# A change to a kernel

A Trainium2 kernel in raw Bass. Each change is traced through the code before it is run; then its result is given, and at the end why.

## The inputs

The reference program's inputs, by name, type and shape:

~~~text
x: float32 [12500, 32]
src: int32 [400000]
dst: int32 [400000]
edge_attr_16: float32 [400000, 16]
edge_attr_32: float32 [400000, 32]
L0_gnn_w1a: float32 [48, 96]
L0_gnn_b1a: float32 [96]
L0_gnn_w1b: float32 [96, 96]
L0_gnn_b1b: float32 [96]
L0_gnn_w2a: float32 [128, 48]
L0_gnn_b2a: float32 [48]
L0_gnn_w2b: float32 [48, 32]
L0_gnn_b2b: float32 [32]
L1_gnn_eps: float32 [1]
~~~

## The kernel

This version passes the check below. Parts that the changes do not touch are left out, as marked.

~~~python
from collections import namedtuple
from contextlib import ExitStack
import concourse.bass as bass
from concourse import mybir
P = 128
WINDOW = 48
WINDOW_SHARE_BITS = 16
WINDOW_SHARE = -(-(1 << WINDOW_SHARE_BITS) // WINDOW)
TILES = 5
CHUNK = TILES * P
SLOTS = 5
ROW_PAD = SLOTS
# ... lines 13 to 24 left out
Pick = namedtuple("Pick", "slot tile row place")
# ... lines 26 to 37 left out
def step_on(turn, steps):
    return Turn(turn.half, turn.offset + steps)
# ... lines 40 to 46 left out
def since(homes, n):
    count = len(homes)
    for back in range(1, count + 1):
        if homes[(n - back) % count] == homes[n]:
            return back
def gnn_kernel(nc, x, src_cols, src_picks, dst_cols, dst_rows, edge16, edge32, w1a, b1a, w1b_t, b1b,
# ... lines 53 to 62 left out
    ITERS = CHUNKS // SLOTS
# ... lines 64 to 76 left out
    AHEAD = 3
# ... lines 78 to 103 left out
    with ExitStack() as ctx:
# ... lines 105 to 160 left out
        bank = [ctx.enter_context(nc.psum_tensor(f"bank{k}", [P, PSUM_COLS], F32)) for k in range(8)]
# ... lines 162 to 201 left out
        def rows_of_batch(picks, b):
            rows = [pick.row for pick in picks if pick.slot in BATCH_SLOTS[b]]
# ... lines 204 to 253 left out
        def segments(blocks):
            for j in range(PIECES):
                piece = piece_blocks(j)
                first, last = max(piece.start, blocks.start), min(piece.stop, blocks.stop)
                if first < last:
                    yield j, slice(first - piece.start, last - piece.start), slice(first - blocks.start, last - blocks.start)
# ... lines 260 to 271 left out
        def subtract_high(engine, blocks, high, p):
            for j, of_piece, of_step in segments(blocks):
                whole_blocks = slice(blocks.start + of_step.start, blocks.start + of_step.stop)
                last = engine.tensor_tensor(piece_of(part_low, j)[:, :, of_piece].rearrange("p f b -> p b f"),
                                            hidden[0:NP, whole_blocks, :], high[:, of_step, :], ALU.subtract)
            last.then_inc(p["split"], 1)
        def copy_high(blocks, high, p):
            for j, of_piece, of_step in segments(blocks):
                last = nc.scalar.copy(piece_of(part_high, j)[:, :, of_piece].rearrange("p f b -> p b f"),
                                      high[:, of_step, :])
            last.then_inc(p["high_copied"], 1)
# ... lines 283 to 575 left out
        def sum_near_windows(layer, scope):
# ... lines 577 to 579 left out
            multiplied = sem("multiplied") if layer == 0 else None
# ... lines 581 to 583 left out
            rectified = sem(f"rectified{layer}")
# ... lines 585 to 588 left out
            PICKS = [len(some) for some in picks]
            ROUND = sum(PICKS)
# ... lines 591 to 598 left out
            picks_copied = sem("picks_copied") if layer == 0 else None
# ... lines 600 to 644 left out
            def batch_hot(b, parity):
                first = PIECES * P * sum(pick.slot < BATCH_SLOTS[b][0] for pick in picks[1])
                rows = rows_of_batch(picks[parity], b)
                return owner_hot[0:NP, first:first + PIECES * P * (rows.stop - rows.start)]
            def pick_hot(pick, j, parity):
                b = BATCH_OF_SLOT[pick.slot]
                hots = batch_hot(b, parity).rearrange("p (j s e) -> p j s e", j=PIECES, e=P)
                return hots[:, j, pick.row - rows_of_batch(picks[parity], b).start, :]
            if layer == 0:
                LOOK, SELECT = 3, 3
                edge_home = [k % 3 for k in range(SLOTS)]
                pick_home = [5 + n % 2 for n in range(ROUND)]
                wide_home = [0, 1, 2, 0, 1] * 2
            else:
                LOOK, SELECT = 2, 1
# ... lines 660 to 671 left out
            placed_home = [n % 2 for n in range(ROUND)]
# ... lines 673 to 676 left out
            def picks_of(k, turn):
                return [n for n, pick in enumerate(picks[odd(turn)]) if pick.slot == k]
            def tiles_in(k, parity):
                return TILES - sum(pick.slot == k for pick in picks[parity])
            def picks_before(turn):
                return before(turn, *PICKS)
            def chunks_before(turn):
                return before(turn, SLOTS, SLOTS)
# ... lines 685 to 688 left out
            def picks_ahead(k, turn):
                if layer == 0:
                    return sum(pick.slot < k - 1 for pick in picks[odd(turn)]) - (k == 0)
                return sum(pick.slot < k for pick in picks[odd(turn)])
            def at(turn, k):
                return step_on(turn, k // SLOTS), k % SLOTS
# ... lines 695 to 711 left out
            FIRST, BEFORE_LAST, LAST = Turn(0, 0), Turn(0, ITERS - 2), Turn(0, ITERS - 1)
            HALVES = (ITERS - 1) // 2
            with nc.Block(no_gpsimd_drain=True) as block:
# ... lines 715 to 735 left out
                        sp.wait_ge(owners_out, ROWS_MOVED)
                        load_owners(0, owner_in, owners_in[0][0])
                    else:
                        sp.wait_ge(hidden_read, 1)
                        load_owners(1, owners_of(Turn(0, 1)), owners_in[1][1])
                    if layer == 0:
                        sp.dma_start(destinations[:, :, :], dst_cols).then_inc(destinations_in, 16)
                        exchange_bounds()
                        sp.dma_start(eps_col[:, :], eps.partition_broadcast(P)).then_inc(late_weights_in, 16)
                        sp.dma_start(bias_self[:, :], b2a.partition_broadcast(P)).then_inc(late_weights_in, 16)
                        for j in range(2):
                            sp.dma_start(w_out[j * R_PAD:j * R_PAD + H2, j, :], w2b).then_inc(late_weights_in, 16)
                            sp.dma_start(w_out[j * R_PAD + H2:j * R_PAD + H2C, j, :],
                                         b2b.unsqueeze(0)).then_inc(late_weights_in, 16)
                    if layer == 0:
                        with sp.Fori(0, ITERS - 1) as i:
                            sp.wait_ge(squares_up, NBATCHES * i + NBATCHES)
                            load_owners(i + 1, owner_in, owners_in[0][0])
                    else:
                        def load_second_next(turn):
                            i = number(turn)
                            sp.wait_ge(squares_up, NBATCHES * i + NBATCHES)
                            load_owners(i + 2, owners_of(turn), owners_in[1][odd(turn)])
                        with sp.Fori(0, HALVES - 1) as half:
                            load_second_next(Turn(half, 0))
                            load_second_next(Turn(half, 1))
                        load_second_next(Turn(0, ITERS - 3))
                    if layer:
                        for part in range(OUT_PARTS):
                            sp.wait_ge(joined, (part + 1) * BATCHES // OUT_PARTS)
                            move_rows(sp, lambda rows: out_view[rows, out_blocks(part), :],
                                      lambda rows: nodes[rows, out_blocks(part), :], stored)
                        sp.wait_ge(stored, ROWS_MOVED * OUT_PARTS)
                @block.gpsimd
                def _(pool):
                    def gathers(k, turn, first=False):
                        if layer == 0:
                            pool.wait_ge(rectified, chunks_before(turn) + (k + 1))
                        elif not first:
                            pool.wait_ge(added, chunks_before(turn) + (k + 1))
                        if not first:
                            if k == 0:
                                pool.wait_ge(indexed, number(turn))
                            pool.wait_ge(pieces_summed, picks_before(turn) + (ROUND + picks_ahead(k, turn)))
                        pool.sem_inc(opened, 1)
                        for t in range(tiles_in(k, odd(turn))):
                            if t == tiles_in(k, odd(turn)) // 2 and not first:
                                pool.wait_ge(halves_summed, picks_before(turn) + (picks_ahead(k, turn) + 1))
                                pool.sem_inc(opened, 1)
                            pool.indirect_dma_start(
                                gathered_rows(k, row)[:, t, :], None, table,
                                bass.IndirectOffsetOnAxis(ap=index(k, odd(turn))[:, t:t + 1], axis=0)
                            ).then_inc(gather_in[k], 16)
                    for k in range(SLOTS):
                        gathers(k, FIRST, first=True)
                    with pool.Fori(0, HALVES) as half:
                        count_ahead(pool, half)
                        for offset in (1, 2):
                            for k in range(SLOTS):
                                gathers(k, Turn(half, offset))
                    if layer:
                        pool.wait_ge(summed, SLOTS * ITERS + SLOTS)
                        for q in range(BATCHES):
                            if by_pool(q):
                                line_up(nc.gpsimd.tensor_copy, pool, q, lined_by_pool)
                @block.tensor
                def _(pe):
                    def sum_pieces(n, turn, early=False):
                        pick, home = picks[odd(turn)][n], place_in_round(n, turn)
                        if n == picks_of(BATCH_SLOTS[BATCH_OF_SLOT[pick.slot]][0], turn)[0]:
                            pe.wait_ge(owners_hot[BATCH_OF_SLOT[pick.slot]], number(turn) + 1)
                        if early or layer and since(pick_home, home) < 6:
                            pe.wait_ge(pieces_placed, picks_before(turn) + (n + ROUND + 1 - since(pick_home, home)))
                        for m, (j, part) in enumerate(products_of_a_pick):
                            rows = piece_of(part, j)
                            last = nc.tensor.matmul(
                                bank[pick_home[home]][:, 0:PITCH * D].rearrange(
                                    "p (f b) -> p f b", b=PITCH)[:, :, 0:rows.shape[2]],
                                pick_hot(pick, j, odd(turn)), rows,
                                start=(m == 0), stop=(m == len(products_of_a_pick) - 1))
# ... lines 816 to 824 stand in the diff
                        if k == 0:
                            pe.wait_ge(edge_in, 16 * number(turn) + 16)
                        pe.wait_ge(picks_copied, picks_before(turn) + (picks_of(k, turn)[0] + ROUND + 1))
                        nc.tensor.matmul(bank[edge_home[k]][:, 0:TILES * H1], edge_t(k, odd(turn)),
                                         w_edge[:, :, :].rearrange("p t n -> p (t n)"),
                                         start=True, stop=True).then_inc(multiplied, 1)
                    def scatter(k, turn):
                        pe.wait_ge(rectified, chunks_before(turn) + (k + SLOTS + 1))
                        pe.wait_ge(hot, chunks_before(turn) + (k + 1))
                        pe.wait_ge(summed, chunks_before(turn) + (k + SLOTS + 1 - len(window_banks)))
                        for t in range(TILES):
                            last = nc.tensor.matmul(bank[window_home(k, turn)][0:summands, 0:WINDOW],
                                                    summand(k, t), onehot[k][:, t, :],
                                                    start=(t == 0), stop=(t == TILES - 1))
                        last.then_inc(windows, 1)
                    def chunks(turn, first=False, last=False):
                        for k in range(SLOTS):
                            if not (last and k + LOOK >= SLOTS):
# ... lines 843 to 848 stand in the diff
                                    turn_pick(n, later)
# ... lines 850 to 858 stand in the diff
                    if layer == 0:
                        pe.sem_inc(multiplied, SLOTS)
                        pe.sem_inc(picks_turned, ROUND)
                        pe.wait_ge(mean_weights_in, 16 * N_MEAN_WEIGHTS)
                        nc.tensor.matmul(bank[window_banks[1]][0:SUMS, 0:H2], w1b_ext_t[0:H1, :], w2a_low[0:H1, :],
                                         start=True, stop=True).then_inc(w_mean_made, 1)
                    for k in range(LOOK):
                        for n in picks_of(k, FIRST):
                            sum_pieces(n, FIRST, early=layer == 0 and n >= 2)
# ... lines 868 to 874 stand in the diff
                    with pe.Fori(0, HALVES - 1) as half:
                        count_ahead(pe, half)
                        chunks(Turn(half, 1))
                        chunks(Turn(half, 2))
                    chunks(BEFORE_LAST)
                    chunks(LAST, last=True)
                    scatter(SLOTS - 1, LAST)
                    if layer:
                        for q in range(BATCHES):
                            if q >= len(bank):
                                pe.wait_ge(joined, q - len(bank) + 1)
                            pe.wait_ge(lined_by_pool if by_pool(q) else lined_by_scalar, lined_count(q))
                            for j in range(BATCH):
                                last = nc.tensor.transpose(bank[q % len(bank)][0:NP, j * P:(j + 1) * P],
                                                           lined_rows(q)[:, j, :], ident[:, :])
                            last.then_inc(turned, 1)
                @block.scalar
                def _(act):
                    def make_hots(b, turn):
                        i, past = number(turn), step_on(turn, -1)
                        used = [n for k in BATCH_SLOTS[b] for n in picks_of(k, past)]
                        if b == 0:
                            wait_for_owners(act, turn)
                        if layer and b < 2:
                            act.wait_ge(pieces_summed, picks_before(past) + (ROUND + used[-1] + 1))
                        whole_batch = batch_hot(b, odd(turn))
                        hots = whole_batch.rearrange("p (j e) -> p j e", j=PIECES)
                        rows = owners_of(turn)[0:NP, rows_of_batch(picks[odd(turn)], b), :].rearrange("p r e -> p (r e)")
                        for j in range(PIECES):
                            last = nc.scalar.activation(hots[:, j, :], rows, ACT.Square,
                                                        bias=minus_piece[0:NP, j:j + 1], scale=1.0)
                        last.then_inc(squares_up, 1)
                        act.wait_ge(squares_up, NBATCHES * i + (b + 1))
                        nc.scalar.activation(whole_batch, whole_batch.bitcast(F32), ACT.Relu, bias=1.0,
                                             scale=-1.0).then_inc(owners_hot[b], 1)
                    def copy_pick(n, turn):
                        slot = picks[odd(turn)][n].slot
                        act.wait_ge(picks_turned, picks_before(turn) + (n + ROUND + 1))
                        nc.scalar.copy(edge_t(slot, odd(turn))[PICK_ROW:P, :], bank[7][PICK_ROW:P, 0:P]
                                       ).then_inc(picks_copied, 1)
                    def rectify(k, turn):
                        if layer:
                            act.wait_ge(rows_split, chunks_before(turn) + (k + 1))
                            nc.scalar.activation(message_parts[:, k, :, 0:2 * D], message[k][:, :, 0:2 * D],
                                                 ACT.Relu).then_inc(rectified, 1)
                        else:
                            act.wait_ge(added, chunks_before(turn) + (k + SLOTS + 1))
                            tiles = tiles_in(k, odd(turn))
                            nc.scalar.activation(message[k][:, TILES - 1, 0:row],
                                                 bank[edge_home[k]][:, (TILES - 1) * H1:TILES * H1], ACT.Relu)
                            nc.scalar.activation(message[k][:, 0:tiles, 0:row], gathered_rows(k, row)[:, 0:tiles, :],
                                                 ACT.Relu).then_inc(rectified, 1)
                    def load_edges(turn):
                        i, slots = number(turn), slots_of(odd(turn))
                        if layer == 0:
                            act.dma_start(edges[0:EDGE_ROWS, slots, 0:P],
                                          edge16[bass.ds(SLOTS * i, SLOTS), :, :].rearrange("k d e -> d k e")
                                          ).then_inc(edge_in, 16)
                        else:
                            act.dma_start(edges[:, slots, :],
                                          edge32[bass.ds(SLOTS * i, SLOTS), :, :, :].rearrange("k p t d -> p k (t d)")
# ... lines 936 to 948 stand in the diff
                                        make_hots(b, step_on(turn, 1))
                    act.sem_inc(rectified, SLOTS)
                    if layer == 0:
                        act.sem_inc(picks_copied, ROUND)
                        make_hots(0, FIRST)
                        make_hots(1, FIRST)
                        act.wait_ge(bounds_ready, 2)
                        nc.scalar.copy(sums[:, SCRATCH_EDGES:SCRATCH_ROWS],
                                       zero_col[:, 0:1].broadcast_to([P, SCRATCH_ROWS - SCRATCH_EDGES])
                                       ).then_inc(cleared_low, 1)
                        for k in range(2):
                            for n in picks_of(k, FIRST):
                                copy_pick(n, FIRST)
                        make_hots(2, FIRST)
                    else:
                        make_hots(0, FIRST)
                        make_hots(1, FIRST)
                        make_hots(2, FIRST)
                    with act.Fori(0, HALVES) as half:
                        count_ahead(act, half)
                        chunks(Turn(half, 0))
                        chunks(Turn(half, 1))
                    chunks(LAST, last=True)
                    if layer:
                        act.wait_ge(summed, SLOTS * ITERS + SLOTS)
                        for q in range(BATCHES):
                            if not by_pool(q):
                                line_up(nc.scalar.copy, act, q, lined_by_scalar)
                @block.vector
                def _(dve):
                    def find_extremes():
                        dve.wait_ge(rows_in, ROWS_MOVED * SLOTS)
                        nc.vector.tensor_reduce(low[0:ITERS, :], by_iter[0:ITERS, :, :], AX.X, ALU.min
                                                ).then_inc(extremes, 1)
                        nc.vector.tensor_reduce(high[0:ITERS, :], by_iter[0:ITERS, :, :], AX.X, ALU.max
                                                ).then_inc(extremes, 1)
                        dve.wait_ge(extremes, 2)
                    def find_bounds():
                        nc.vector.memset(low_i[:, :], 0).then_inc(bound_steps, 1)
                        nc.vector.memset(far_n[:, :], 0).then_inc(bound_steps, 1)
                        dve.wait_ge(bound_steps, 2)
                        nc.vector.tensor_scalar(low_i[0:ITERS, 0:SLOTS], low[0:ITERS, :], 0.0, float(N - 1), ALU.max,
                                                ALU.min).then_inc(bounds_ready, 1)
                        nc.vector.tensor_tensor(far_i[0:ITERS, 0:SLOTS], high[0:ITERS, :], low[0:ITERS, :],
                                                ALU.subtract).then_inc(bound_steps, 1)
                        dve.wait_ge(bound_steps, 3)
                        nc.vector.tensor_scalar(far_i[0:ITERS, 0:SLOTS], far_i[0:ITERS, 0:SLOTS],
                                                float(WINDOW_SHARE), None, ALU.mult).then_inc(bound_steps, 1)
                        dve.wait_ge(bound_steps, 4)
                        nc.vector.tensor_single_scalar(far_n[0:ITERS, 0:SLOTS], far_i[0:ITERS, 0:SLOTS],
                                                       WINDOW_SHARE_BITS, ALU.arith_shift_right
                                                       ).then_inc(bounds_ready, 1)
                    def find_offsets():
                        dve.wait_ge(bounds_in, 48)
                        dve.wait_ge(destinations_in, 16)
                        nc.vector.tensor_tensor(offsets, destinations[:, :, :],
                                                spread(base_all[:, :], TILES, 2), ALU.subtract).then_inc(offset_ready, 1)
                        dve.wait_ge(offset_ready, 1)
                    def finish_preparation():
                        nc.vector.tensor_reduce(far_max[:, :], fars[:, :], AX.X, ALU.max).then_inc(farthest, 1)
                        dve.wait_ge(late_weights_in, 16 * N_LATE_WEIGHTS)
                        nc.vector.tensor_scalar(one_eps[:, :], eps_col[:, :], 1.0, None, ALU.add)
                        nc.vector.tensor_tensor(self_part[0:NP, :, :], self_part[0:NP, :, :],
                                                spread(bias_self[0:NP, :], BLOCKS, 1), ALU.add)
                        dve.wait_ge(farthest, 1)
                        nc.vector.tensor_copy(far_flag[:, :], far_max[:, :])
                    def select(n, turn, early=False):
                        pick, place = picks[odd(turn)][n], place_in_round(n, turn)
                        placed = placed_rows[placed_home[place]]
                        done = picks_before(turn)
                        dve.wait_ge(pieces_summed, done + (n + ROUND + 1))
                        if early:
                            dve.wait_ge(picked, done + (n + ROUND + 1 - since(placed_home, place)))
                        if n == 0:
                            dve.wait_ge(laid_out, 2 * number(turn) + 2)
                        nc.vector.scalar_tensor_tensor(
                            out=placed[:, :, :], in0=spread(window_f[:, 0:PITCH], D, 1),
                            scalar=places_now[:, odd(turn), pick.place:pick.place + 1],
                            in1=bank[pick_home[place]][:, 0:PITCH * D].rearrange("p (f b) -> p f b", f=D),
                            op0=ALU.is_equal, op1=ALU.mult).then_inc(pieces_placed, 1)
                        dve.wait_ge(pieces_placed, done + (n + ROUND + 1))
                        if layer == 0:
                            rows = wide_rows[wide_home[place]][:, PICK_ROW:P]
                        else:
                            rows = gathered_rows(pick.slot, row)[:, pick.tile, :]
# ... lines 1034 to 1038 left out
                    def add_edges(k, turn):
                        counts = [16 * tiles_in(k, parity) for parity in range(2)]
                        dve.wait_ge(gather_in[k], before(turn, *counts) + counts[odd(turn)])
                        if layer == 0:
                            dve.wait_ge(multiplied, chunks_before(turn) + (k + SLOTS + 1))
                            tiles = tiles_in(k, odd(turn))
                            other = bank[edge_home[k]][:, 0:tiles * H1].rearrange("p (t n) -> p t n", n=H1)
                        else:
                            if k == 0:
                                dve.wait_ge(edge_in, 16 * number(turn) + 16)
                            dve.wait_ge(picked, picks_before(turn) + (picks_of(k, turn)[-1] + ROUND + 1))
# ... lines 1050 to 1054 left out
                    def split_rows(k, turn):
                        rows = row_sums(k, turn)
                        high, low_rest = message[k][:, :, 0:D], message[k][:, :, D:2 * D]
                        dve.wait_ge(added, chunks_before(turn) + (k + SLOTS + 1))
# ... lines 1059 to 1061 left out
                        dve.wait_ge(rows_masked, chunks_before(turn) + (k + 1))
# ... lines 1063 to 1068 left out
                    def add_window(k, turn, base):
                        dve.wait_ge(windows, chunks_before(turn) + (k + SLOTS + 1))
                        dve.wait_ge(summed, chunks_before(turn) + (k + SLOTS))
# ... lines 1072 to 1085 left out
                    def chunks(turn, first=False, last=False):
                        skipped = 2 if first else 0
                        bases_now = window_bases(SLOTS * number(turn) - 2 + skipped, SLOTS - skipped)
                        if not last:
                            next_indices(step_on(turn, 1))
                            lay_out(step_on(turn, 1))
                        for k in range(SLOTS):
                            earlier, slot = at(turn, k - 2)
# ... lines 1094 to 1098 left out
                            if closes:
                                add_window(slot, earlier, base)
                            mark(k, turn)
                            if not (last and k + SELECT >= SLOTS):
                                later, slot = at(turn, k + SELECT)
                                for n in picks_of(slot, later):
                                    select(n, later)
# ... lines 1106 to 1109 left out
                    dve.sem_inc(pieces_placed, ROUND)
                    dve.sem_inc(picked, ROUND)
# ... lines 1112 to 1124 left out
                    lay_out(FIRST)
                    for k in range(SELECT):
                        for n in picks_of(k, FIRST):
                            select(n, FIRST, early=n >= 2)
                    if layer == 0:
                        dve.wait_ge(cleared_low, 1)
                    chunks(FIRST, first=True)
# ... lines 1132 to 1138 left out
                    chunks(LAST, last=True)
# ... lines 1140 to 1155 left out
        def sum_far_windows(layer):
# ... lines 1157 to 1159 left out
            near = [TILES - sum(pick.slot == k for pick in LAYER_PICKS[0][0]) for k in range(SLOTS)]
# ... lines 1161 to 1213 left out
            def add_window(base, w):
                with nc.Block() as block:
# ... lines 1216 to 1228 left out
                    def _(pe):
                        pe.wait_ge(hot, 1)
                        for t in range(TILES):
                            last = nc.tensor.matmul(bank[3][0:width, 0:WINDOW], message[0][:, t, 0:width],
                                                    far_onehot[:, t, :], start=(t == 0), stop=(t == TILES - 1))
                        last.then_inc(window, 1)
                clear(moved, hot, window)
            some = nc.values_load(far_flag[0:1, 0:1], min_val=0, max_val=N)
            with nc.If(some > 0):
                with nc.Fori(0, ITERS) as i:
                    for k in range(SLOTS):
                        chunk_messages(i, k)
                        base = nc.values_load(bases[0:1, bass.ds(ROW_PAD * i + k, 1)], min_val=0, max_val=N - 1)
                        last = nc.values_load(fars[0:1, bass.ds(ROW_PAD * i + k, 1)], min_val=0,
                                              max_val=(N - 1) // WINDOW)
                        with nc.Fori(1, last + 1) as w:
# ... lines 1245 to 1252 left out
        def update_nodes(scope):
            inverse = sb("inverse", [P, 2, BATCH], scope=scope)
            update = sb("update", [P, AHEAD, BATCH, R_PAD], scope=scope)
# ... lines 1256 to 1285 left out
            TURN, OUTPUT = AHEAD, AHEAD + 2
            def blocks(q):
                return slice(q * BATCH, (q + 1) * BATCH)
            with nc.Block(no_gpsimd_drain=True) as block:
                @block.tensor
                def _(pe):
                    def mean(q):
# ... lines 1293 to 1295 left out
                        for j in range(BATCH):
                            last = nc.tensor.matmul(bank[q % AHEAD][0:NP, j * P:(j + 1) * P],
                                                    lined_sums[0:SUMS, q % LINED, j, :], w_mean[0:SUMS, :],
                                                    start=True, stop=True)
                        last.then_inc(means, 1)
                    def turn(q):
# ... lines 1302 to 1306 left out
                        for j in range(PAIRS):
                            last = nc.tensor.transpose(
# ... lines 1309 to 1311 left out
                        last.then_inc(turned, 1)
# ... lines 1313 to 1315 left out
                    for q in range(BATCHES):
# ... lines 1317 to 1321 left out
                        for j in range(PAIRS):
                            last = nc.tensor.matmul(bank[OUTPUT + q % 2][0:NP, j * P:(j + 1) * P],
# ... lines 1324 to 1326 left out
                        last.then_inc(outputs, 1)
# ... lines 1328 to 1330 left out
                def _(act):
                    def rectify(q):
                        act.wait_ge(shifted, q + 1)
                        nc.scalar.activation(update[0:NP, q % AHEAD, :, 0:H2], update[0:NP, q % AHEAD, :, 0:H2],
                                             ACT.Relu).then_inc(updates, 1)
# ... lines 1336 to 1344 left out
                    rectify(0)
                    for q in range(BATCHES):
                        if q + 1 < BATCHES:
                            rectify(q + 1)
# ... lines 1349 to 1486 left out
~~~

## The check

Each version is built for the chip and then run in the instruction-level simulator with its race detector on. The run must end, and the outputs must be finite and agree with the reference within bounds. A version can fail by a data race, a semaphore race, a deadlock, NaN or inf, wrong values, a read of memory that it has not written, or a refusal by the build. The simulator fills memory that was never written with NaN and refuses most reads of bytes that still belong to an earlier tile. The race detector takes semaphore waits and drains, with what follows from them, as order. Queue order serves between TensorE's matmuls and transposes, except in the row-tile case below; on another engine it does not order a compute instruction's write after an earlier compute instruction's read, whatever the distance. It also counts as data races, when nothing orders them, two engines on one PSUM bank and 32-partition quadrant, reads included; two matmuls from different row tiles of one tiling mode into one bank and quadrant; and two Pool instructions in which different Q7 cores both read or both write the same 16 partitions, the cores being counted from each operand's start partition. A wait on an engine's compute instruction covers its earlier compute instructions. Most reads of SBUF or PSUM bytes last written under another tensor's name are refused, padding included.

## Change 1, to the kernel above

~~~diff
--- before.py
+++ after.py
@@ -816,9 +816,10 @@
                             if m == len(products_of_a_pick) // 2 - 1:
                                 last.then_inc(halves_summed, 1)
                         last.then_inc(pieces_summed, 1)
-                    def turn_pick(n, turn):
+                    def turn_pick(n, turn, early=False):
                         pe.wait_ge(picked, picks_before(turn) + (n + ROUND + 1))
-                        pe.wait_ge(picks_copied, picks_before(turn) + (n + ROUND))
+                        if early:
+                            pe.wait_ge(picks_copied, picks_before(turn) + (n + ROUND))
                         nc.tensor.transpose(bank[7][:, 0:P], wide_rows[wide_home[place_in_round(n, turn)]][:, :],
                                             ident[:, :]).then_inc(picks_turned, 1)
                     def edge_products(k, turn):
@@ -843,6 +844,9 @@
                                 later, slot = at(turn, k + LOOK)
                                 for n in picks_of(slot, later):
                                     sum_pieces(n, later)
+                            if layer == 0 and not (last and k + 1 >= SLOTS):
+                                later, slot = at(turn, k + 1)
+                                edge_products(slot, later)
                             if layer == 0 and not (last and k + 2 >= SLOTS):
                                 later, slot = at(turn, k + 2)
                                 for n in picks_of(slot, later):
@@ -850,9 +854,6 @@
                             if not (first and k == 0):
                                 earlier, slot = at(turn, k - 1)
                                 scatter(slot, earlier)
-                            if layer == 0 and not (last and k + 1 >= SLOTS):
-                                later, slot = at(turn, k + 1)
-                                edge_products(slot, later)
                     pe.sem_inc(windows, SLOTS)
                     pe.wait_ge(ramps_ready, (layer + 1) * len(ramp))
                     pe.sem_inc(pieces_summed, ROUND)
@@ -868,7 +869,7 @@
                     if layer == 0:
                         for k in range(2):
                             for n in picks_of(k, FIRST):
-                                turn_pick(n, FIRST)
+                                turn_pick(n, FIRST, early=True)
                         edge_products(0, FIRST)
                         pe.wait_ge(w_mean_copied, 1)
                     chunks(FIRST, first=True)
@@ -936,13 +937,13 @@
                                           ).then_inc(edge_in, 16)
                     def chunks(turn, last=False):
                         for k in range(SLOTS):
-                            rectify(k, turn)
-                            if k == 0 and not last:
-                                load_edges(step_on(turn, 1))
                             if layer == 0 and not (last and k + 2 >= SLOTS):
                                 later, slot = at(turn, k + 2)
                                 for n in picks_of(slot, later):
                                     copy_pick(n, later)
+                            rectify(k, turn)
+                            if k == 0 and not last:
+                                load_edges(step_on(turn, 1))
                             if not last:
                                 for b in range(NBATCHES):
                                     if GEN_STEP[b] == k:
~~~

### Trace

1. Hunks in order.
 - `turn_pick` gains `early`. Its wait on `picks_copied`, which guards bank 7, now runs only when `early` is set.
 - In the tensor `chunks`, `edge_products(k + 1)` moves ahead of `turn_pick(k + 2)` and `scatter(k - 1)`. It touches banks `edge_home`, `edge_t`, `multiplied` and `picks_copied`.
 - It is removed from its old place, after `scatter`.
 - The prologue's turns pass `early=True`.
 - In the scalar `chunks`, `copy_pick(k + 2)` moves ahead of `rectify(k)` and `load_edges`. It touches bank 7, `edge_t` and `picks_copied`.

2. Bank 7. Does a transpose overwrite a pick that is not yet copied? `wide_home` has ten entries, matching a `ROUND` of 10. `copy_pick` writes the same `edge_t(slot)[PICK_ROW:P, :]` for every pick of a slot, and `edge_products` waits for `picks_of(k, turn)[0]` alone, so the printed code fits one pick per slot. At tensor step 0, `edge_products(1)` waits for the copy of pick 1, then `turn_pick` writes pick 2. At step 3, the wait for pick 4 precedes the transpose of pick 5. At step 4, the wait for pick 5 precedes pick 6. In the prologue `early=True` keeps the wait. Closed by `pe.wait_ge(picks_copied, ... picks_of(k, turn)[0] + ROUND + 1)`.

3. Do the moved waits make a cycle? Tensor step k needs the copy of pick k+1, which the scalar queue issues at its step k-1, or in its prologue for picks 0 and 1. That copy needs the transpose of tensor step k-1. `rectify(k)` needs `added` of k, which needs the edge product of tensor step k-1. `load_edges` is issued at scalar step 0 and first needed at tensor step 4. No printed wait points forward, so no deadlock appears.

4. Edge banks. `edge_home = [k % 3 for k in range(SLOTS)]` gives [0, 1, 2, 0, 1]. Slots 3 and 4 use banks 0 and 1. The next turn's slots 0 and 1 use the same banks, only two chunks later. For slot 2 the distance is five, and for slots 3 and 4 it is three.

5. Who reads these banks? `add_edges` on the vector engine takes `bank[edge_home[k]]` as `other`. `rectify` on the scalar engine reads `bank[edge_home[k]][:, (TILES - 1) * H1:TILES * H1]`. The product for a reused bank must follow both, and `edge_products` itself waits only on `edge_in` and `picks_copied`.

6. The old order at tensor step 4: `scatter(3)` waited with `rectified >= chunks_before + 3 + SLOTS + 1`, then the product for next-turn slot 0 wrote bank 0. The wait covered `rectify(3)` and, through `added`, the vector read. The copy of next-turn pick 0, issued after `rectify(3)`, covered it as well.

7. The new order at the first turn's step 4: the product for slot 0 of turn 1 precedes `scatter(3)`. The latest scatter behind it is `scatter(2)` of step 3, which waits for the sixth-to-eighth range, ending at `rectified >= 8`. That is the initial 5 plus slots 0 to 2, so it does not cover `rectify(3)`.

8. Does `picks_copied` still cover it? The product waits for 10 + 5 + 1 = 16, the copy of pick 5. The scalar queue now issues that copy at step 3 before `rectify(3)`. The wait therefore covers `rectify(2)` and earlier only. Both old protections are gone together.

9. Can another wait cover it? The tensor queue's `turn_pick(5)` at step 3 waits on `picked`, set by the vector engine's `select` at its step 2; that says nothing of `rectify(3)`. `hot` and `summed` in `scatter(2)` come from the vector side for chunk 2 and earlier. `sum_pieces` of next-turn slot 2 may wait on `owners_hot` if slot 2 opens a batch. That would cover `rectify(3)` only if `GEN_STEP` of that batch were 3 or more; `BATCH_SLOTS` and `GEN_STEP` are left out. The layer-1 guard `if layer and b < 2` suggests smaller steps for the early batches, since later ones would need no such wait.

10. The neighbouring case: at the next turn's step 0 the product for slot 1 writes bank 1, last read by `rectify(4)`. The copy of pick 6 is now issued before `rectify(4)`, and the scatter of slot 4 comes after the product. The same order is missing a second time. Correction to step 7: the wait there is exactly `rectified >= 8`.

11. Slots 3 and 4 within a turn: the product for slot 3 at step 2 follows `scatter(0)` of step 1, which covers bank 0's slot 0. The product for slot 4 at step 3 follows `scatter(1)`. These close.

12. The moved product is a tensor write against a scalar read in the same bank and quadrants. The Trainium skill's PSUM page makes that a collision whatever the address, and engines are ordered only by semaphores. Bank 7 and the queue order hold. The forecast is a data race on bank 0 at the end of the first layer-0 turn, then bank 1, with wrong values only as a consequence. The residual doubt is the unseen `GEN_STEP`.

Verdict before the run: it fails with a data race (chance of passing: 8 in 100).

### Result

The version failed with a data race.

~~~text
PsumBankConflict: PSUM bank conflict (core 0): PE WRITE(bank0) and the earlier Activation READ(bank0) both use PSUM bank 0, partitions 0-31, and nothing orders them: the earlier instruction is Activation instruction #150 and engine PE is only synchronized with Activation instructions through #149.
Prior Instruction I-2137 : ACT Activation wait:S[added0]>=R[Activation_tmp_2017] out=[dt.float32@messages_set+1843:[[2425, 128], [1, 96]]] in=[dt.float32@bank0_set+384:[[512, 128], [1, 96]], 0, 1, 0] func=ActivationFunctionType.Relu 
Current Instruction I-1349 :  PE Matmult wait:S[picks_copied]>=16 out=[dt.float32@bank0_set:[[512, 128], [1, 480]]] in=[dt.float32@w_edge_set:[[480, 128], [1, 480]], dt.float32@edges_set+800:[[1600, 128], [1, 128]]] start_tensor_calc=True stop_tensor_calc=True tile_size=(128, 128) tile_position=(0, 0)  update:S[multiplied]++1
~~~

## Why change 1 failed

Another version passed the same check. Against the failing version:

~~~diff
--- before.py
+++ after.py
@@ -826,6 +826,7 @@
                         if k == 0:
                             pe.wait_ge(edge_in, 16 * number(turn) + 16)
                         pe.wait_ge(picks_copied, picks_before(turn) + (picks_of(k, turn)[0] + ROUND + 1))
+                        pe.wait_ge(rectified, chunks_before(turn) + (k + SLOTS + 1 - since(edge_home, k)))
                         nc.tensor.matmul(bank[edge_home[k]][:, 0:TILES * H1], edge_t(k, odd(turn)),
                                          w_edge[:, :, :].rearrange("p t n -> p (t n)"),
                                          start=True, stop=True).then_inc(multiplied, 1)
~~~

The moved `edge_products` call and the moved `copy_pick` call together cause the conflict. `edge_home = [k % 3 for k in range(SLOTS)]` puts slots 3 and 0 on bank 0. At step 4 of the first layer-0 turn, the tensor queue writes next-turn slot 0 before `scatter(3)`. Its copy wait is 5 + 0 + 10 + 1 = 16, as in the message. On the scalar queue, `copy_pick(n, later)` for that pick now precedes `rectify(3)`, so the wait ends just before the read of `bank[edge_home[k]][:, (TILES - 1) * H1:TILES * H1]`. That fits the message's #149 and #150. `scatter(2)` supplies only `rectified` >= 8, which covers slots 0 to 2.

In the passing kernel, `scatter(3)` ran before the product and the copy came after `rectify(3)`. Either one ordered the read.

The added wait needs 5 + 0 + 6 - 2 = 9, which includes `rectify(3)` and, through `added`, the vector read. For slot 1 it needs 10. It is a cure.

The deciding rule is in the message and on the PSUM page: two engines on one bank and quadrant need an order. A chip could be harmed too (not run): hardware does not arbitrate, and an early product also overwrites unread columns.

The trace in hindsight. Steps 7 and 8 decided it: `rectified` reaches only 8, and the copy wait of 16 ends before `rectify(3)`. The message shows the same wait, bank and scalar read.

Step 9 left a doubt over the unprinted `GEN_STEP` and `BATCH_SLOTS`, and its remark that the guard "suggests smaller steps" was a guess. The message settles it: the tensor engine is synchronized through #149, so no other wait covered the read.

Step 10's second fault, slot 1 against `rectify(4)` on bank 1, was not run in the failing version. The passing version does not have it, since its wait there is 5 + 1 + 6 - 2 = 10. Step 2's single pick per slot agrees with the 16.

To carry over. When a PSUM write is moved ahead of another call on its queue, and a semaphore-raising copy ahead of a read on the reader's queue, recount which read of the reused bank each remaining wait covers, including across the turn boundary.
